# A change to a kernel

A Trainium2 kernel in Tile for eight cores. Each change is traced through the code before it is run; then its result is given, and at the end why.

## The inputs

From the reference program:

~~~python
kernel_name = 'mk_conv_seq_d1_conv_nhwc64_3acdc1'
_drawn_inputs = setup_float32
def setup_float32(seed: int = 0):
    np.random.seed(seed)
    _w = jnp.asarray
    def _rec_inputs():
        import jax
        import jax.numpy as jnp
        _gk = jax.random.key(0)
        x = -0.000125 + 0.9999 * jax.random.normal(jax.random.fold_in(_gk, 1), (8, 128, 512, 64), jnp.float32)
        return x
    x = _rec_inputs()
    def _L0_conv_setup():
        import jax, jax.numpy as jnp
        import numpy as np
        B, C, N, T = (8, 128, 512, 64)
        key = jax.random.key(0)
        ks = jax.random.split(key, 16)
        s = 0.05
        return {'x': jax.random.normal(ks[0], (B, C, N, T), jnp.float32), 'W_w': jax.random.normal(ks[1], (C, C), jnp.float32) * s, 'W_b': jax.random.normal(ks[2], (C,), jnp.float32) * s, 'conv_w': jax.random.normal(ks[3], (C, C), jnp.float32) * s, 'conv_b': jax.random.normal(ks[4], (C,), jnp.float32) * s, 'theta': jax.random.normal(ks[5], (C, C), jnp.float32) * s, 'memory': jax.random.normal(ks[6], (N, C), jnp.float32) * s, 'a_vec': jax.random.uniform(ks[7], (2 * C, 1), jnp.float32) * s, 'cw': jax.random.normal(ks[8], (N, N), jnp.float32) * s, 'cwa': jax.random.normal(ks[9], (N, N), jnp.float32) * s, 'fc_w': jax.random.normal(ks[10], (1, 2), jnp.float32) * s, 'fc_b': jax.random.normal(ks[11], (1,), jnp.float32) * s, 'emb': jax.random.normal(ks[12], (1, C, N, 1), jnp.float32), 'cheb': jax.random.normal(ks[13], (1, N, N), jnp.float32)}
    _L0_conv_all = _L0_conv_setup()
    _L0_conv_in = {k: v for k, v in _L0_conv_all.items() if k in ('W_w', 'W_b', 'conv_w', 'conv_b', 'theta', 'memory', 'a_vec', 'cw', 'cwa', 'fc_w', 'fc_b', 'emb', 'cheb', )}
    del _L0_conv_all
    return {
        "x": x,
        "L0_conv_W_w": _L0_conv_in["W_w"],
        "L0_conv_W_b": _L0_conv_in["W_b"],
        "L0_conv_conv_w": _L0_conv_in["conv_w"],
        "L0_conv_conv_b": _L0_conv_in["conv_b"],
        "L0_conv_theta": _L0_conv_in["theta"],
        "L0_conv_memory": _L0_conv_in["memory"],
        "L0_conv_a_vec": _L0_conv_in["a_vec"],
        "L0_conv_cw": _L0_conv_in["cw"],
        "L0_conv_cwa": _L0_conv_in["cwa"],
        "L0_conv_fc_w": _L0_conv_in["fc_w"],
        "L0_conv_fc_b": _L0_conv_in["fc_b"],
        "L0_conv_emb": _L0_conv_in["emb"],
        "L0_conv_cheb": _L0_conv_in["cheb"],
    }
def setup_float32(seed=0):
    import zlib
    import numpy as np
    out = dict(_drawn_inputs(seed))
    spreads = {}
    factors = {'L0_conv_W_w': 7.439,
     'L0_conv_W_b': 4.09,
     'L0_conv_conv_w': 3.678,
     'L0_conv_theta': 3.4,
     'L0_conv_memory': 200.0,
     'L0_conv_a_vec': 8.0,
     'L0_conv_cw': 8.0,
     'L0_conv_cwa': 200.0,
     'L0_conv_fc_w': 200.0,
     'L0_conv_conv_b': 8.0}
    for name, (base, spread) in spreads.items():
        noise = np.random.default_rng([zlib.crc32(name.encode()), seed]).standard_normal(out[name].shape)
        drawn = base * np.exp(spread * noise) if base else spread * noise
        out[name] = jnp.asarray(drawn.astype(out[name].dtype))
    for name, factor in factors.items():
        out[name] = (out[name] * factor).astype(out[name].dtype)
    return out
def setup_inputs():
    return {k: jnp.asarray(v).astype(jnp.bfloat16) for k, v in setup_float32(0).items()}
~~~

## The kernel

This version passes the check below.

~~~python
from concourse import mybir, bass, masks
from concourse.libnrt import get_dma_mask_from_physical, logical_to_physical_core_id
BF = mybir.dt.bfloat16
F32 = mybir.dt.float32
I32 = mybir.dt.int32
ALU = mybir.AluOpType
ACT = mybir.ActivationFunctionType
AX = mybir.AxisListType
C, N, T = 128, 512, 64
SCALE = 1.0 / (128.0 ** 0.5)
NDROP = N - int(N * 0.8)
MC = 128
SC = 32
TQ = 16
NB = 4
STEPS = N // SC
NS0, NS1 = 6, 4
RS, NST = 5, 3
NA = 2
NL = 12
ALAG, KLAG = 2, 3
NEG = -3.0e38
W = 8
DAMP = (1.0, 1.0, 0.8, 0.6)
def input_shard_spec():
    quarter = ("core_b", "hbm")
    return {
        "x": ("core_a", None, None, quarter),
        "L0_conv_cw": (quarter, None),
        "L0_conv_cwa": (quarter, None),
    }
def kernel(tc, ins, outs):
    nc = tc.nc
    x, out = ins["x"], outs[0]
    SP, POOL, DVE = mybir.EngineType.SP, mybir.EngineType.Pool, mybir.EngineType.DVE
    from contextlib import ExitStack
    with ExitStack() as es:
        big = es.enter_context(tc.sbuf_pool(name="big", bufs=1))
        cst = es.enter_context(tc.sbuf_pool(name="cst", bufs=1))
        wk = es.enter_context(tc.sbuf_pool(name="wk", bufs=1))
        sm = es.enter_context(tc.sbuf_pool(name="sm", bufs=2))
        rxp = es.enter_context(tc.sbuf_pool(name="rx", bufs=1))
        psb = es.enter_context(tc.psum_pool(name="psb", bufs=2))
        pss = es.enter_context(tc.psum_pool(name="pss", bufs=4))
        es.enter_context(tc.manual_schedule())
        xs = [big.tile([128, N, TQ], BF, name=f"x{k}") for k in range(NB)]
        rx = [rxp.tile([128, SC * T], BF, name=f"r{i}") for i in range(RS)]
        pieces = [rxp.tile([128, 3, SC * TQ], BF, name=f"pc{i}") for i in range(NS0)]
        staging = [rxp.tile([128, SC, T], BF, name=f"st{i}") for i in range(NST)]
        hpr = [rxp.tile([128, 3, N], F32, name=f"hpr{i}") for i in range(2)]
        adjs = [rxp.tile([128, 4, N], BF, name=f"adj{i}") for i in range(2)]
        hps = [rxp.tile([128, N], F32, name=f"hp{i}") for i in range(2)]
        wraw = {k: cst.tile([128, 128], BF, name="raw" + k) for k in ("W_w", "theta", "conv_w")}
        vec = cst.tile([128, 4], BF, name="vec")
        memr = cst.tile([128, 4, 128], BF, name="memr")
        fcr = cst.tile([128, 3], BF, name="fcr")
        cwn = cst.tile([128, N], BF, name="cwn")
        cwan = cst.tile([128, N], BF, name="cwan")
        embt = cst.tile([128, N], BF, name="embt")
        nc.scalar.dma_start(out=wraw["W_w"][:], in_=ins["L0_conv_W_w"][:, :])
        for j in range(4):
            nc.sync.dma_start(out=xs[0][:, j * 128:(j + 1) * 128, :], in_=x[0][:, j * 128:(j + 1) * 128, :])
        nc.scalar.dma_start(out=vec[:, 0:1], in_=ins["L0_conv_W_b"].rearrange("(p o) -> p o", o=1))
        nc.scalar.dma_start(out=vec[:, 1:2], in_=ins["L0_conv_a_vec"][0:128, :])
        nc.scalar.dma_start(out=vec[:, 2:3], in_=ins["L0_conv_a_vec"][128:256, :])
        nc.scalar.dma_start(out=vec[:, 3:4], in_=ins["L0_conv_conv_b"].rearrange("(p o) -> p o", o=1))
        for k in ("theta", "conv_w"):
            nc.sync.dma_start(out=wraw[k][:], in_=ins["L0_conv_" + k][:, :])
        nc.sync.dma_start(out=memr[:], in_=ins["L0_conv_memory"].rearrange("(a p) c -> p a c", p=128))
        nc.scalar.dma_start(out=fcr[:, 0:2], in_=ins["L0_conv_fc_w"][:, :].broadcast_to([128, 2]))
        nc.scalar.dma_start(out=fcr[:, 2:3], in_=ins["L0_conv_fc_b"].rearrange("(p o) -> p o", o=1).broadcast_to([128, 1]))
        nc.sync.dma_start(out=cwn[:], in_=ins["L0_conv_cw"][:, :])
        nc.sync.dma_start(out=cwan[:], in_=ins["L0_conv_cwa"][:, :])
        nc.sync.dma_start(out=embt[:], in_=ins["L0_conv_emb"][0, :, :, 0])
        ident = cst.tile([128, 128], BF, name="ident")
        masks.make_identity(nc, ident[:])
        def transpose_to(dst, src):
            pt = pss.tile([128, 128], BF, name="ps")
            nc.tensor.transpose(pt[:], src, ident[:])
            nc.vector.tensor_copy(dst, pt[:])
        def hpart(k):
            ph = pss.tile([128, N], F32, name="ps")
            for i in range(4):
                for t in range(TQ):
                    nc.tensor.matmul(ph[:, i * 128:(i + 1) * 128], WwT[:], xs[k][:, i * 128:(i + 1) * 128, t], start=(i == 0 and t == 0), stop=(t == TQ - 1), skip_group_check=True)
            nc.scalar.copy(hps[k % 2][:], ph[:])
        warm = pss.tile([128, 128], F32, name="ps")
        for _ in range(36):
            nc.tensor.matmul(warm[:], ident[:], ident[:], start=True, stop=True)
        WwT = cst.tile([128, 128], BF, name="WwT")
        thT = cst.tile([128, 128], BF, name="thT")
        cvT = cst.tile([128, 128], BF, name="cvT")
        transpose_to(WwT[:], wraw["W_w"][:])
        hpart(0)
        vf = cst.tile([128, 4], F32, name="vf")
        nc.vector.tensor_copy(vf[:], vec[:])
        wb64 = cst.tile([128, 1], F32, name="wb64")
        nc.vector.tensor_scalar_mul(wb64[:], vf[:, 0:1], float(T))
        a2b = cst.tile([128, 128], F32, name="a2b")
        nc.vector.memset(a2b[:], 1.0)
        nc.vector.tensor_scalar_mul(a2b[:], a2b[:], vf[:, 2:3])
        transpose_to(thT[:], wraw["theta"][:])
        transpose_to(cvT[:], wraw["conv_w"][:])
        memT = cst.tile([128, N], F32, name="memT")
        for i in range(4):
            transpose_to(memT[:, i * 128:(i + 1) * 128], memr[:, i, :])
        P2T = cst.tile([128, 128], BF, name="P2T")
        PT = cst.tile([128, 128], BF, name="PT")
        brow = cst.tile([1, 128], BF, name="brow")
        pa = pss.tile([128, 128], F32, name="ps")
        nc.tensor.matmul(pa[:], thT[:], cvT[:], start=True, stop=True)
        nc.vector.tensor_copy(P2T[:], pa[:])
        pb = pss.tile([128, 128], F32, name="ps")
        nc.tensor.matmul(pb[:], wraw["W_w"][:], P2T[:], start=True, stop=True)
        nc.vector.tensor_copy(PT[:], pb[:])
        pc = pss.tile([1, 128], F32, name="ps")
        nc.tensor.matmul(pc[:], vec[:, 0:1], P2T[:], start=True, stop=True)
        nc.vector.tensor_copy(brow[:], pc[:])
        fcf = cst.tile([128, 3], F32, name="fcf")
        nc.vector.tensor_copy(fcf[:], fcr[:])
        nc.vector.tensor_scalar_mul(cwn[:], cwn[:], -1.0)
        nc.vector.tensor_scalar_mul(cwan[:], cwan[:], -1.0)
        embx = cst.tile([128, N, 8], BF, name="embx")
        onesr = cst.tile([1, 128], BF, name="onesr")
        nc.vector.memset(onesr[:], 1.0)
        onec = cst.tile([128, 1], F32, name="onec")
        nc.vector.memset(onec[:], 1.0)
        newton = cst.tile([128, 1 + len(DAMP)], F32, name="newton")
        for n, v in enumerate((1.8 / N,) + tuple(7.4 / N / N * g for g in DAMP)):
            nc.vector.memset(newton[:, n:n + 1], v)
        iota = cst.tile([128, 2 * W], F32, name="iota")
        for n in range(2 * W):
            nc.gpsimd.memset(iota[:, n:n + 1], float(n))
        brows = cst.tile([128, 128], F32, name="brows")
        pd = pss.tile([128, 128], F32, name="ps")
        nc.tensor.matmul(pd[:], onesr[:], brow[:], start=True, stop=True)
        nc.vector.tensor_copy(brows[:], pd[:])
        qv = (nc.vector.partition_id() % 4) * 128
        def mix(k, y, i, q, dve=False):
            py = pss.tile([128, 4, 128], F32, name="ps")
            for j in range(4):
                nc.tensor.matmul(py[:, j, :], xs[k][:, i * 128:(i + 1) * 128, q * 4 + j], PT[:], start=(j == 0), stop=(dve and j == 3), skip_group_check=True)
            yv = y[:, i, q * 4:(q + 1) * 4, :]
            if dve:
                nc.vector.tensor_add(yv, py[:], brows[:, None, :].broadcast_to([128, 4, 128]))
            else:
                nc.tensor.matmul(py[:], onesr[:], brow[:, None, :].broadcast_to([1, 4, 128]), start=False, stop=True, skip_group_check=True)
                nc.scalar.copy(yv, py[:])
        def ytile():
            return wk.tile([128, 4, TQ, 128], BF, name="y", bufs=2)
        def adjacency(k):
            hr = hpr[k % 2]
            h = wk.tile([128, N], F32, name="h")
            nc.vector.scalar_tensor_tensor(h[:], hps[k % 2][:], wb64[:], hr[:, 0, :], ALU.add, ALU.add)
            nc.vector.tensor_add(h[:], h[:], hr[:, 1, :])
            nc.vector.tensor_add(h[:], h[:], hr[:, 2, :])
            hl = wk.tile([128, 128], F32, name="hl")
            nc.vector.tensor_copy(hl[:], h[:, bass.ds(qv, 128)])
            mx = sm.tile([128, 2], F32, name="mx")
            nm = sm.tile([128, 2], F32, name="nm")
            s = sm.tile([128, 2], F32, name="s")
            r = sm.tile([128, 2], F32, name="r")
            E = []
            for j, rhs in enumerate((memT, h)):
                l = pss.tile([128, N], F32, name="ps")
                nc.tensor.matmul(l[:], hl[:], rhs[:], start=True, stop=True)
                if j:
                    pw1 = pss.tile([128, 1], F32, name="ps")
                    nc.tensor.matmul(pw1[:], hl[:], vf[:, 1:2], start=True, stop=True)
                    pw2 = pss.tile([128, N], F32, name="ps")
                    nc.tensor.matmul(pw2[:], a2b[:], h[:], start=True, stop=True)
                yield f"l{j}"
                Ej = wk.tile([128, N], F32, name=f"E{j}")
                nc.vector.tensor_scalar(Ej[:], l[:], 0.0, 0.0, ALU.max, ALU.max, accum_out=mx[:, j:j + 1])
                nc.vector.tensor_scalar_mul(nm[:, j:j + 1], mx[:, j:j + 1], -SCALE)
                nc.scalar.activation(Ej[:], Ej[:], ACT.Exp, bias=nm[:, j:j + 1], scale=SCALE, accum_out=s[:, j:j + 1])
                E.append(Ej)
                yield f"e{j}"
            wh1 = sm.tile([128, 1], F32, name="wh1")
            nc.vector.tensor_copy(wh1[:], pw1[:])
            nc.vector.reciprocal(r[:, 0:1], s[:, 0:1])
            aw = wk.tile([128, N], F32, name="aw")
            nc.vector.scalar_tensor_tensor(aw[:], pw2[:], wh1[:], cwn[:], ALU.add, ALU.mult)
            nc.vector.tensor_mul(r[:, 0:1], r[:, 0:1], fcf[:, 0:1])
            yield "aw"
            nc.vector.tensor_scalar(E[0][:], E[0][:], r[:, 0:1], fcf[:, 2:3], ALU.mult, ALU.add)
            nc.vector.reciprocal(r[:, 1:2], s[:, 1:2])
            nc.vector.tensor_mul(E[0][:], E[0][:], cwan[:])
            nc.vector.tensor_mul(r[:, 1:2], r[:, 1:2], fcf[:, 1:2])
            nc.vector.tensor_add(E[0][:], E[0][:], aw[:])
            nc.vector.scalar_tensor_tensor(E[1][:], E[1][:], r[:, 1:2], cwan[:], ALU.mult, ALU.mult)
            ng = aw
            mn = sm.tile([128, 1], F32, name="mn")
            nc.vector.tensor_tensor_reduce(ng[:], E[1][:], E[0][:], 1.0, 3.0e38, ALU.add, ALU.min, mn[:])
            S = sm.tile([128, 1], F32, name="S")
            rs = sm.tile([128, 1], F32, name="rs")
            Ef, cut = E
            nc.scalar.activation(Ef[:], ng[:], ACT.Exp, bias=mn[:], scale=-1.0, accum_out=S[:])
            yield "ng"
            sa = sm.tile([128, 1], F32, name="sa")
            steps_ = sm.tile([128, 1 + len(DAMP)], F32, name="nw")
            nc.vector.tensor_scalar(cut[:], ng[:], 0.0, 0.0, ALU.max, ALU.add, accum_out=sa[:])
            nc.vector.tensor_scalar_mul(steps_[:], newton[:], sa[:])
            t = steps_[:, 0:1]
            for n in range(len(DAMP)):
                d = sm.tile([128, 1], F32, name="d")
                nc.vector.tensor_scalar(cut[:], ng[:], t, -float(NDROP - W), ALU.is_gt, ALU.add, accum_out=d[:])
                tn = sm.tile([128, 1], F32, name="tn")
                nc.vector.scalar_tensor_tensor(tn[:], d[:], steps_[:, 1 + n:2 + n], t, ALU.mult, ALU.add)
                t = tn[:]
            left = sm.tile([128, 1], F32, name="left")
            nc.vector.tensor_scalar(cut[:], ng[:], t, float(NDROP), ALU.is_gt, ALU.subtract, accum_out=left[:])
            dev = sm.tile([128, 1], F32, name="dev")
            off = sm.tile([128, 1], F32, name="off")
            nc.vector.tensor_scalar(dev[:], left[:], -float(W), None, ALU.add)
            nc.vector.scalar_tensor_tensor(dev[:], dev[:], 1.0, dev[:], ALU.mult, ALU.mult)
            nc.vector.tensor_scalar(off[:], dev[:], float(W * W), None, ALU.is_gt)
            yield "off"
            poff = pss.tile([1, 1], F32, name="ps")
            nc.tensor.matmul(poff[:], off[:], onec[:], start=True, stop=True)
            never = sm.tile([128, 2 * W], F32, name="never")
            nc.vector.tensor_scalar(never[:], iota[:], left[:], 3.0e38, ALU.is_ge, ALU.mult)
            nc.vector.scalar_tensor_tensor(cut[:], cut[:], NEG, ng[:], ALU.mult, ALU.add)
            nc.vector.reciprocal(rs[:], S[:])
            nc.scalar.activation(Ef[:], Ef[:], ACT.Copy, scale=rs[:])
            noff = sm.tile([1, 1], I32, name="noff")
            m8 = sm.tile([128, 8], F32, name="m8")
            for i in range(2 * W // 8):
                nc.vector.max(m8[:], cut[:])
                nc.vector.tensor_add(m8[:], m8[:], never[:, 8 * i:8 * i + 8])
                nc.vector.match_replace(cut[:], m8[:], cut[:], NEG)
                if i == 0:
                    nc.vector.tensor_copy(noff[:], poff[:])
            fall = nc.values_load(noff[0:1, 0:1], engines=[DVE], min_val=0, max_val=128, skip_runtime_bounds_check_because="a count of rows of a 128-row tile")
            with tc.If(fall > 0):
                for i in range(-(-NDROP // 8)):
                    nc.vector.max(m8[:], cut[:] if i else ng[:])
                    if 8 * (i + 1) > NDROP:
                        nc.vector.memset(m8[:, NDROP - 8 * i:8], 3.0e38)
                    nc.vector.match_replace(cut[:], m8[:], cut[:] if i else ng[:], NEG)
            ng = cut
            aos[k] = wk.tile([128, N], BF, name="ao", bufs=2)
            nc.vector.scalar_tensor_tensor(aos[k][:], ng[:], -1.0e38, Ef[:], ALU.is_gt, ALU.mult)
        def until(stages, mark):
            for m in stages:
                if m == mark:
                    return
        small = [(m0, SC, 0, TQ) for m0 in range(0, N, SC)]
        large = [(m0, MC, t0, 8) for m0 in range(0, N, MC) for t0 in range(0, TQ, 8)]
        units = [small[:8] + large[4:]] + [small[:4] + large[2:]] * (NB - 1)
        def unit_pe(k, y, u):
            m0, mw, t0, tw = units[k][u]
            adj = adjs[k % 2]
            po = psb.tile([128, 1024], F32, name="pb")
            pv = po[:, :tw * mw].rearrange("p (t m) -> p t m", t=tw)
            per = 512 // mw
            for tt in range(tw):
                for i in range(4):
                    nc.tensor.matmul(pv[:, tt, :], y[:, i, t0 + tt, :], adj[:, i, m0:m0 + mw], start=(tt % per == 0 and i == 0), stop=(tt % per == per - 1 and i == 3), skip_group_check=True)
            tmp = wk.tile([128, 1024], BF, name="tmp", bufs=3)
            nc.scalar.activation(tmp[:, :tw * mw].rearrange("p (m t) -> p m t", t=tw), pv.rearrange("p t m -> p m t"), ACT.Identity, bias=vf[:, 3:4])
            return tmp
        def unit_mul(k, u, tmp):
            m0, mw, t0, tw = units[k][u]
            tv = tmp[:, :tw * mw].rearrange("p (m a t) -> p m a t", t=8, a=tw // 8)
            ev = embx[:, m0:m0 + mw, :]
            nc.vector.tensor_mul(tv, tv, ev[:, :, None, :].broadcast_to([128, mw, tw // 8, 8]))
        def unit_add(k, u, tmp):
            m0, mw, t0, tw = units[k][u]
            xsl = xs[k][:, m0:m0 + mw, t0:t0 + tw]
            nc.vector.tensor_add(xsl, tmp[:, :tw * mw].rearrange("p (m t) -> p m t", t=tw), xsl)
        total = NB * STEPS
        n_sems = NS0 + NS0 // 2 + NA * NS1 + 2 * RS + 4 * NB + NL
        aos = {}
        shared = [t[:] for t in rx + pieces + hpr + adjs]
        with tc.collective(replica_groups=[list(range(8))], sems=n_sems, shared_outs=shared) as cc:
            sems = list(cc.sems)
            def take(n):
                r = sems[:n]
                del sems[:n]
                return r
            psem, pcred0, pcred1, rsem, rcred, hsem, asem, hdone, adone, lanes = take(NS0), take(NS0 // 2), take(NA * NS1), take(RS), take(RS), take(NB), take(NB), take(NB), take(NB), take(NL)
            state = {}
            def exchange(events, on_rank0=None, on_group1=None):
                for arm in tc.SwitchCoreId([POOL, SP], n=128):
                    rank = arm.logical % 8
                    j, q = divmod(rank, 4)
                    phys = [logical_to_physical_core_id(arm.logical - rank + r, arm.node_id_4, trn_type="TRN2") for r in range(8)]
                    def mask(a, b):
                        return get_dma_mask_from_physical(phys[a], phys[b])
                    count, pending = state.setdefault(arm.logical, ([0], {}))
                    def settle(lane):
                        inc, srcs = pending.pop(lane)
                        cc.wait_inc(lanes[lane], inc, acquire_for_writing=srcs, block_collective=True)
                    def lane_for(inc, srcs):
                        lane = count[0] % NL
                        count[0] += 1
                        if lane in pending:
                            settle(lane)
                        pending[lane] = inc, srcs
                        return lanes[lane]
                    def settle_sends_of(tiles):
                        names = {t.tensor.name for t in tiles}
                        for lane in [l for l, (_, srcs) in pending.items() if any(x.tensor.name in names for x in srcs)]:
                            settle(lane)
                    def send(dst, src, sem, r, done=None):
                        m = mask(rank, r)
                        cc.remote_dma(dst, src, remote_sem=sem, dma_engine_mask=m, pid=phys[r] % 8, routing_id=arm.pa.rid, local_sem=done or lane_for(m.bit_count(), [src]))
                    def credit(sem, r, tiles):
                        cc.remote_sem_update(sem, dma_engine_mask=1 << (mask(rank, r).bit_length() - 1), release=tiles, pid=phys[r] % 8, routing_id=arm.pa.rid, local_sem=lane_for(1, []))
                    def arrivals(peers):
                        return sum(mask(4 * j + p, rank).bit_count() for p in peers)
                    def sent(done, tiles, v):
                        cc.wait_inc(done[v], sum(mask(rank, 4 * j + p).bit_count() for p in peers), acquire_for_writing=[tiles[v % len(tiles)][:]] if tiles is hps else [tiles[v][:]], block_collective=True)
                    def store_rx(v):
                        k, c = divmod(v, STEPS)
                        r = rx[v % RS]
                        cc.wait_inc(rsem[v % RS], mask(4 + v % NA, 0).bit_count(), acquire=[r[:]])
                        nc.sync.dma_start(out=out[4 + k].rearrange("e m t -> e (m t)")[:, c * SC * T:(c + 1) * SC * T], in_=r[:])
                    peers = [(q + d) % 4 for d in range(1, 4)]
                    for kind, v in (on_rank0 if on_rank0 and rank == 0 else on_group1 if on_group1 and j else events):
                        if kind == "H":
                            for p in peers:
                                send(hpr[v % 2][:, q - (q > p), :], hps[v % 2][:], hsem[v], 4 * j + p, hdone[v])
                            if v > 1:
                                sent(adone, aos, v - 2)
                        elif kind == "h":
                            cc.wait_inc(hsem[v], arrivals(peers), acquire=[hpr[v % 2][:]])
                        elif kind == "B":
                            adj = adjs[v % 2]
                            for p in peers:
                                send(adj[:, q, :], aos[v][:], asem[v], 4 * j + p, adone[v])
                            nc.gpsimd.tensor_copy(adj[:, q, :].bitcast(F32), aos[v][:].bitcast(F32))
                            sent(hdone, hps, v)
                        elif kind == "b":
                            adj = adjs[v % 2]
                            cc.wait_inc(asem[v], arrivals(peers), acquire=[adj[:]])
                        if kind in "HhBb":
                            continue
                        if kind == "end":
                            if rank == 0:
                                store_rx(total - 1)
                            for v in range(NB - 2, NB):
                                sent(adone, aos, v)
                            break
                        k, c = divmod(v, STEPS)
                        a = v % NA if j else 0
                        turn = v // NA if j else v
                        ns = NS1 if j else NS0
                        sl = turn % ns
                        pc = pcred1[a * NS1 + sl] if j else pcred0[sl // 2]
                        turns = total // NA if j else total
                        if kind == "S" and q != a:
                            if turn >= ns and (j or turn % 2 == 0):
                                cc.wait_inc(pc, 1, block_collective=True)
                            send(pieces[sl][:, q - (q > a), :], xs[k][:, c * SC:(c + 1) * SC, :].rearrange("p m t -> p (m t)"), psem[sl], 4 * j + a)
                        if kind == ("A" if j else "S") and q == a:
                            st = staging[turn % NST]
                            settle_sends_of([st[:]])
                            cc.wait_inc(psem[sl], arrivals(peers), acquire=[pieces[sl][:]])
                            for p in [q] + peers:
                                src = xs[k][:, c * SC:(c + 1) * SC, :] if p == q else pieces[sl][:, p - (p > q), :].rearrange("p (m t) -> p m t", t=TQ)
                                nc.gpsimd.tensor_copy(st[:, :, p * TQ:(p + 1) * TQ].bitcast(F32), src.bitcast(F32))
                            if j and turn + ns < turns:
                                for p in peers:
                                    credit(pc, 4 * j + p, [pieces[sl][:]])
                            if not j and turn % 2 and turn - 1 + ns < turns:
                                for p in peers:
                                    credit(pc, p, [pieces[sl - 1][:], pieces[sl][:]])
                            rs = v % RS
                            flat = st[:].rearrange("p m t -> p (m t)")
                            if j:
                                if v >= RS:
                                    cc.wait_inc(rcred[rs], 1, block_collective=True)
                                send(rx[rs][:], flat, rsem[rs], 0)
                            else:
                                cols = slice(c * SC * T, (c + 1) * SC * T)
                                nc.sync.dma_start(out=out[k].rearrange("e m t -> e (m t)")[:, cols], in_=flat)
                                if v:
                                    store_rx(v - 1)
                        if kind == "K" and rank == 0 and v + RS < total:
                            credit(rcred[v % RS], 4 + (v + RS) % NA, [rx[v % RS][:]])
                    if events and events[-1][0] == "end":
                        for lane in list(pending):
                            settle(lane)
            def steps(p0, p1, lag=ALAG):
                ev = []
                for p in range(p0, p1):
                    ev.append(("S", p))
                    if p - lag >= p0:
                        ev.append(("A", p - lag))
                    if p >= KLAG:
                        ev.append(("K", p - KLAG))
                return ev + [("A", p) for p in range(p1 - lag, p1)]
            y = ytile()
            exchange([("H", 0), ("h", 0)])
            for q in range(4):
                mix(0, y, 0, q)
            for kk in range(1, NB):
                nc.scalar.dma_start(out=xs[kk][:], in_=x[kk])
            stages = adjacency(0)
            nc.gpsimd.tensor_copy(embx[:], embt[:, :, None].broadcast_to([128, N, 8]))
            until(stages, "aw")
            for q in range(4):
                mix(0, y, 1, q)
            until(stages, "ng")
            for q in range(4):
                mix(0, y, 2, q)
            hpart(1)
            until(stages, None)
            for q in range(4):
                mix(0, y, 3, q, dve=True)
            exchange([("B", 0), ("b", 0)])
            exchange([("H", 1), ("h", 1)])
            for k in range(NB):
                p0 = k * STEPS
                last = k + 1 == NB
                pos = {u: unit_pe(k, y, u) for u in range(2)}
                def issue(*us):
                    for u in us:
                        pos[u] = unit_pe(k, y, u)
                def finish(*us, ahead=True):
                    for u in us:
                        tmp = pos.pop(u)
                        unit_mul(k, u, tmp)
                        unit_add(k, u, tmp)
                        if ahead and u + 2 < len(units[k]):
                            issue(u + 2)
                if last:
                    finish(0, 1, 2, 3)
                    exchange(steps(p0, p0 + 4, 1))
                    finish(4, 5)
                    exchange(steps(p0 + 4, p0 + 8))
                    finish(6, 7)
                    exchange(steps(p0 + 8, p0 + 12))
                    finish(8, 9)
                    exchange(steps(p0 + 12, total) + [("end", 0)])
                    break
                yn = ytile()
                stages = adjacency(k + 1)
                finish(0, 1, 2)
                if k == 0:
                    until(stages, "l0")
                finish(3)
                exchange(steps(p0, p0 + 4, 1))
                until(stages, "e0")
                if k == 0:
                    finish(4, 5)
                    until(stages, "l1")
                    finish(6, 7, ahead=False)
                else:
                    until(stages, "l1")
                    finish(4, 5, ahead=False)
                exchange(steps(p0 + 4, p0 + 8))
                until(stages, "e1")
                n = len(units[k])
                issue(n - 4, n - 3)
                until(stages, "ng")
                finish(n - 4, n - 3)
                for q in range(4):
                    mix(k + 1, yn, 0, q)
                if k + 2 < NB:
                    hpart(k + 2)
                until(stages, None)
                finish(n - 2, n - 1)
                for q in range(4):
                    mix(k + 1, yn, 1, q)
                for i in (2, 3):
                    for q in range(4):
                        mix(k + 1, yn, i, q, dve=q != 1)
                S, A, K = ({p: (e, p0 + p - d) for p in range(8, 16)} for e, d in (("S", 0), ("A", 0), ("K", KLAG)))
                B, H = [("B", k + 1)], [("H", k + 2)] * (k + 2 < NB)
                h = [("h", k + 2)] * (k + 2 < NB)
                exchange([S[8], S[9], S[10], S[11]] + B + [S[12], S[13], S[14], S[15]],
                         [S[8], K[8], S[9], K[9], S[10], K[10], S[11], K[11]] + B + [S[12], K[12], S[13], K[13], S[14], K[14]],
                         [S[8], S[9], A[8], S[10], A[9], S[11], A[10], A[11]] + B + [S[12], S[13], A[12], S[14], S[15], A[13]])
                exchange([("b", k + 1)])
                exchange(H + h, [S[15], K[15]] + H + h, [A[14]] + H + [A[15]] + h)
                y = yn
~~~

## The check

Each version is built for the chip and then run in the instruction-level simulator with its race detector on. The run must end, and the outputs must be finite and agree with the reference within bounds. A version can fail by a data race, a semaphore race, a deadlock, NaN or inf, wrong values, a read of memory that it has not written, or a refusal by the build. The simulator fills memory that was never written with NaN and refuses most reads of bytes that still belong to an earlier tile. Tile gives a tile its slot at its first write; tiles of one tag take their slots in the order in which the code first writes them, while other ready work may be reordered; a deadlock over slots is found when the kernel is built.

## Change 1, to the kernel above

~~~diff
--- before.py
+++ after.py
@@ -15,7 +15,7 @@
 NB = 4
 STEPS = N // SC
 NS0, NS1 = 6, 4
-RS, NST = 5, 3
+RS, NST = 6, 4
 NA = 2
 NL = 12
 ALAG, KLAG = 2, 3
@@ -47,7 +47,7 @@
         rx = [rxp.tile([128, SC * T], BF, name=f"r{i}") for i in range(RS)]
         pieces = [rxp.tile([128, 3, SC * TQ], BF, name=f"pc{i}") for i in range(NS0)]
         staging = [rxp.tile([128, SC, T], BF, name=f"st{i}") for i in range(NST)]
-        hpr = [rxp.tile([128, 3, N], F32, name=f"hpr{i}") for i in range(2)]
+        hpr = [rxp.tile([128, 3, N], F32, name=f"hpr{i}") for i in range(1)]
         adjs = [rxp.tile([128, 4, N], BF, name=f"adj{i}") for i in range(2)]
         hps = [rxp.tile([128, N], F32, name=f"hp{i}") for i in range(2)]
         wraw = {k: cst.tile([128, 128], BF, name="raw" + k) for k in ("W_w", "theta", "conv_w")}
@@ -149,7 +149,7 @@
         def ytile():
             return wk.tile([128, 4, TQ, 128], BF, name="y", bufs=2)
         def adjacency(k):
-            hr = hpr[k % 2]
+            hr = hpr[0]
             h = wk.tile([128, N], F32, name="h")
             nc.vector.scalar_tensor_tensor(h[:], hps[k % 2][:], wb64[:], hr[:, 0, :], ALU.add, ALU.add)
             nc.vector.tensor_add(h[:], h[:], hr[:, 1, :])
@@ -321,11 +321,11 @@
                     for kind, v in (on_rank0 if on_rank0 and rank == 0 else on_group1 if on_group1 and j else events):
                         if kind == "H":
                             for p in peers:
-                                send(hpr[v % 2][:, q - (q > p), :], hps[v % 2][:], hsem[v], 4 * j + p, hdone[v])
+                                send(hpr[0][:, q - (q > p), :], hps[v % 2][:], hsem[v], 4 * j + p, hdone[v])
                             if v > 1:
                                 sent(adone, aos, v - 2)
                         elif kind == "h":
-                            cc.wait_inc(hsem[v], arrivals(peers), acquire=[hpr[v % 2][:]])
+                            cc.wait_inc(hsem[v], arrivals(peers), acquire=[hpr[0][:]])
                         elif kind == "B":
                             adj = adjs[v % 2]
                             for p in peers:
@@ -461,8 +461,9 @@
                     mix(k + 1, yn, 0, q)
                 if k + 2 < NB:
                     hpart(k + 2)
+                until(stages, "off")
+                finish(n - 2, n - 1)
                 until(stages, None)
-                finish(n - 2, n - 1)
                 for q in range(4):
                     mix(k + 1, yn, 1, q)
                 for i in (2, 3):
~~~

### Trace

1. The diff, in order:
 - `RS, NST = 6, 4`: rx slots 5→6, staging slots 3→4, and `rsem`, `rcred` one semaphore longer each.
 - `hpr` drops from two tiles to one.
 - `adjacency` reads `hpr[0]`.
 - "H" sends into the peer's `hpr[0]`, and "h" acquires it.
 - `finish(n - 2, n - 1)` moves between the "off" mark and the end of `adjacency`.

2. Does SBUF still hold it? Bytes per partition:
 - big: 4·16384 = 65536.
 - rx pool: 6·4096 + 6·3072 + 4·4096 + 6144 + 2·4096 + 2·2048 = 77824.
 - cst: 18176 for the wide tiles (embx 8192, memT 2048, memr/cwn/cwan/embt 4096, the rest 3840), plus 288 for eight narrow ones padded to 32.
 - wk: h 2048, hl 512, E0/E1 4096, aw 2048, ao 2048, y 32768, tmp 6144 = 49664.
 - sm: 18 tags, 608 padded, twice = 1216.
 
 The sum is 212704. The Trainium skill's SBUF page gives 224 KiB less 16 KiB of descriptor scratch, about 208 KiB = 212992. That leaves a few hundred bytes at most; the net growth is 2048. It fits, narrowly.

3. Semaphores: 6 + 3 + 8 + 12 + 16 + 12 = 57. `take` consumes 6, 3, 8, 6, 6, 4·4, 12 = 57, so none is missing.

4. rx with six slots. Sender of v is rank 4 + v%2, slot v%6. For v = 0..5 no credit is needed. For v = 6, rank 4 waits `rcred[0]`; rank 0 sent it at K(0) to `4 + (v + RS) % NA` = 4. For v = 31, slot 1, rank 5; K(25) credits rank 4 + 31%2 = 5. The last is v = 63, slot 3, credited by K(57); K(58) is stopped by `v + RS < total`. K reaches 60, so every credit is issued. `release=[rx[...]]` ties each credit to the store that read the slot. Credits come with one more slot of slack than five gave, so no new wait cycle appears. Each slot now has one sender parity, and its next increment follows its credit.

5. staging with four slots: turn 4 reuses slot 0. On group 1 `settle_sends_of([st[:]])` settles the lane reading it; on rank 0 the output DMA is a local access that Tile tracks. Lanes still settle before reuse at twelve. Nothing is reused earlier than before.

6. Can H(v) overwrite a peer's `hpr[0]` before that peer has read value v-1? The readers are the three DVE adds at the start of `adjacency(v-1)`. Their result h feeds the logits, E, `ng` and finally `aos[v-1]`, so a peer's B(v-1) send cannot leave before its hpr reads end. Its arrival increments `asem[v-1]`, and "b" waits for all three peers. Order of events: `exchange([("B", 0), ("b", 0)])` precedes `exchange([("H", 1), ("h", 1)])`; in the loop `exchange([("b", k + 1)])` precedes `exchange(H + h, ...)` in all three lists. For k = 0 that puts H(2) after b(1), for k = 1 H(3) after b(2); k = 2 has no H. All peers have therefore consumed v-1 by the time of the wait.

7. Does that wait hold the following send? The "b" wait carries `acquire=[adj[:]]` without `block_collective=True`, unlike credit waits. The data of H(v), `hps`, depends through PE order only on adj v-2, which covered two buffers but not one. So the link rests on the wait and the send sharing an in-order queue under `manual_schedule`. The arms name only POOL and SP, and the wait is written ahead of the send. The printed lines do not show the engine of `wait_inc`. This is a residual data-race risk, not a shown fault.

8. Same-core side: "h"(v) acquires `hpr[0]` before `adjacency(v)` reads it, and `hsem[v]` differs per v, so early arrivals cannot satisfy an older wait. `hps` stays doubled, and `sent(hdone, hps, v)` remains.

9. Moved finish: `finish(n - 4, n - 3)` has already issued units n-2 and n-1, so `pos` holds both. The generator stands at "ng", and "off" comes next. The added multiplies write only `tmp` and `xs[k]`; `poff` is created after "off", so no PSUM slot is held across the move. The match-replace chain and the `If` then run with the same operands. Both units are still finished before the following S(p0+8) sends read `xs[k]`.

10. Forecast: space, credits, slots and stage order close. The riskiest new access is H(v) into the single `hpr[0]`; `exchange([("b", k + 1)])` ahead of H closes it if the queue order holds. A pass is likelier, with a data race as the main alternative.

Verdict before the run: it passes the check (chance of passing: 64 in 100).

### Result

The version failed with a data race.

~~~text
concourse.bass_interp.WorkerRaceCondition: Worker process crashed during simulation: 1 (exit code 1), 2 (exit code 1), 3 (exit code 1), 5 (exit code 1), 6 (exit code 1), 7 (exit code 1), 8 (exit code 1)
Worker 1 raised bass_rust.RaceCondition: Multi-core race on hpr0_137: prior op issued by core 0, current op issued by core 3 (detected on core 0)
WRITE(hpr0_137) without proper synchronization with prior op READ(hpr0_137) which is core 0 DVE instruction #28, but this WRITE is only synchronized with core 0 DVE instructions through #1.
Prior Instruction I-910 : DVE TensorTensor wait:S[DVE_88]>=27 out=[dt.float32@h_907_set:[[512, 128], [1, 512]]] in=[dt.float32@h_907_set:[[512, 128], [1, 512]], dt.float32@hpr0_137_set+1024:[[1536, 128], [1, 512]]] op=AluOpType.add  update:S[DVE_88]++1 layer=timed_kernel
Current Instruction I-1970 :  PL RemoteDMAHostgenTriggerAnt wait:S[monotonic_255]>=R[Pool_monotonic_255_cnt] out=[dt.float32@hpr0_137_set+1024:[[1536, 128], [1, 512]]] in=[dt.float32@hp1_141_set:[[512, 128], [1, 512]]] local_sem_update=SyncUpdate(sync_type='semaphore', id=139, ant_name='collective_38_88', update_mode='sem-add-imm', update_value=16, update_reg=None) dma_engine_masks=[65535] alu_ops=[0] n_srcs=[1] n_dsts=[1] dst_core_ids=[4] dst_routing_ids=[0] dst_write_sems=[131] dst_write_sem_names=['collective_30_88'] src_core_ids=[256] src_read_sems=[256] src_read_sem_names=['']  layer=time [cut]
Prior Instruction Traceback:
File "kernel.py", line 403, in kernel
until(stages, "aw")
File "kernel.py", line 245, in until
for m in stages:
File "kernel.py", line 156, in adjacency
nc.vector.tensor_add(h[:], h[:], hr[:, 2, :])
Current Instruction Traceback:
File "kernel.py", line 414, in tile_own_9892879
~~~

## Trying a fix

Step 7 found this fault. Core 3's H(1), sourced from `hp1`, writes slot 2 (`+1024`) of core 0's `hpr0`, which DVE instruction #28 of `adjacency(0)` reads. The "b" wait orders later uses of `adj` but not this send, so it must also hold the collective's later sends.

~~~diff
--- before.py
+++ after.py
@@ -335,5 +335,5 @@
                         elif kind == "b":
                             adj = adjs[v % 2]
-                            cc.wait_inc(asem[v], arrivals(peers), acquire=[adj[:]])
+                            cc.wait_inc(asem[v], arrivals(peers), acquire=[adj[:]], block_collective=True)
                         if kind in "HhBb":
                             continue
~~~

H(v) now follows all three peers' B(v-1), whose `aos` source follows their hpr reads. The new risk is a deadlock at the blocking "b". Every peer's B precedes its own "b", and the latest needs before B, such as A(p0+11) on K(p0+5), are served before any "b". Space and counts stay as they were. Combining `acquire` with blocking is untried here, a small risk. Chance of passing: 87 in 100.

The patched version passed the check.

The pass confirms that the blocking "b" closes the race and builds without deadlock, also with `acquire`; the patched version was not run on a chip. It cures the fault and keeps the whole change. It orders more than the reported pair needs: a core's later sends now wait at each "b", even b(3), which no H follows. Blocking b(0) alone would cover the reported pair, but no run tried that.

## Why change 1 failed

The deciding rule is the settled one on `cc.wait_inc`: on one of `cc.sems`, without `block_collective=True`, it executes nothing and does not by itself hold a later `cc.remote_dma` with `pid=` that reads none of its `acquire=` buffers. The blocking `sent(hdone, hps, v)` in B(0) covers a core's own H(0) sends, not its peers' reads. Before the change H(1) had a tile of its own, so it needed no order behind the reads of `adjacency(0)`.

The missing order is missing in the program too, but damage would need core 0 to lag behind core 3's whole `adjacency(0)`, and nothing printed shows that lag (not run). On a chip, as far as anything printed shows, only the checker objects.

The trace in hindsight. Step 6 went wrong: "All peers have therefore consumed v-1 by the time of the wait" took "b" ahead of H as an order, though the wait is only declared. Step 7 saw the missing `block_collective=True`, then rested the link on an in-order queue shared by the wait and the send. That is false, since this wait executes nothing and so stands in no queue. Step 7 named only a risk, so "Step 7 found this fault" in the try says too much. Step 10 went wrong in the same way: "closes it if the queue order holds" counts on a wait that no queue holds.

Following `hps[1]` back to `hpart(1)`, ahead of `exchange([("B", 0), ("b", 0)])`, would have shown H(1) with no dependence on any peer's B(0). H(2) does not depend on b(1) through its data either, since `hpart(2)` precedes `unit_pe(1, ...)`, but other waits order it: the blocking credit wait of `S[14]` or `S[15]` ahead of it, or on rank 0 the Pool copies, rests on pieces that the peers sent after `finish(3)`, which follows the `hpr` reads of `adjacency(1)` on DVE. Nothing of that kind stands ahead of H(1).

The recounted sums hold: 212704 bytes and 57 semaphores. The patched version keeps the single `hpr`, the added slots and the moved `finish` of step 9, and passes with them.

To carry over. When a remotely written buffer drops from two slots to one, trace what each next send really depends on, its source data, its blocking waits and the Pool work ahead of it, back to the peer's last read. A `wait_inc` on one of `cc.sems` without `block_collective=True` does not by itself hold a later `cc.remote_dma` with `pid=` that reads none of the buffers it acquires.
